# A change to a kernel

A Trainium2 kernel in raw Bass. Each change is traced through the code before it is run; then its result is given, and at the end why.

## The inputs

From the reference program:

~~~python
kernel_name = 'mk_adj_resnorm_d4_adj_64_10cda7'
~~~

The reference program's inputs, by name, type and shape:

~~~text
x: float32 [4096, 64]
adj: float32 [4096, 4096]
L0_gnn_weight: float32 [4, 64, 64]
L1_gnn_W_gat: float32 [64, 64]
L1_gnn_a_gat: float32 [128, 1]
L1_gnn_w_ih_e: float32 [192, 128]
L1_gnn_w_hh_e: float32 [192, 64]
L1_gnn_b_ih_e: float32 [192]
L1_gnn_b_hh_e: float32 [192]
L1_gnn_w_ih_n: float32 [192, 64]
L1_gnn_w_hh_n: float32 [192, 64]
L1_gnn_b_ih_n: float32 [192]
L1_gnn_b_hh_n: float32 [192]
L2_gnn_weight: float32 [64, 64]
L2_gnn_bias: float32 [64]
L3_gnn_weight: float32 [64, 64]
L3_gnn_bias: float32 [64]
~~~

## The kernel

This version passes the check below. Parts that the changes do not touch are left out, as marked.

~~~python
from contextlib import ExitStack
import numpy as np
import concourse.bass as bass
from concourse import mybir
ALU = mybir.AluOpType
ACT = mybir.ActivationFunctionType
AX_X = mybir.AxisListType.X
F32 = mybir.dt.float32
BF16 = mybir.dt.bfloat16
I16 = mybir.dt.int16
U8 = mybir.dt.uint8
P = 128
N = 4096
F = 64
NB = N // P
QC = 1024
NQ = N // QC
GB = 4
NS = NB // GB
HALF = 512
CB = QC // P
# ... lines 22 to 38 left out
def adjacency_stack(nc, adjT, x, xT, cheb_w, gatWT, gat_a2, wieT, wheT, bie, bhe, winT, whnT, bin_, bhn,
                    w2, b2, w3, b3, out):
    adj_slots = adjT.rearrange("(g k p) (q c) -> p g k q c", k=GB, p=P, c=QC)
    codes_dram = nc.dram_tensor("codes", [SLOTS, 2, P, GB * HALF], U8, kind="Internal").ap()
    ctx = ExitStack()
    with ctx:
        def sb(name, shape, dt=F32):
            return ctx.enter_context(nc.sbuf_tensor(name, shape, dt))
        def sem(name):
            return ctx.enter_context(nc.semaphore(name))
        ps = ctx.enter_context(nc.psum_tensor("ps", [P, 8, HALF], F32))
# ... lines 50 to 52 left out
        Y = sb("Y", [P, NB, F])
# ... lines 54 to 83 left out
        w3_sb = sb("w3_sb", [F, F])
# ... lines 85 to 103 left out
        mask, later = (w[:, 0:GB * HALF].bitcast(BF16).rearrange("p (t k c) -> p t k c", t=2, k=GB) for w in sets)
        xT_parts = [w[0:F, GB * HALF:2 * GB * HALF] for w in sets]
        codes = carve(2 * GB * HALF // 4).bitcast(U8).rearrange("p (t k c) -> p t k c", t=2, k=GB)
# ... lines 107 to 118 left out
        x_q = carve(CB * F).rearrange("p (c f) -> p c f", f=F)
        own = carve(GB * P).rearrange("p (k c) -> p k c", k=GB)
        gate = carve(CB * 2 * F).rearrange("p (c g f) -> p c g f", c=CB, g=2)
        small = carve(16 * 2 * CB).rearrange("p (i c n) -> p i c n", i=16, c=CB)
        code_in = carve(4 * QC, 0).bitcast(U8).rearrange("p (r h k c) -> p r h k c", r=4, h=2, k=GB)
        decay = carve(4 * QC).bitcast(I16).rearrange("p (t k c) -> p t k c", t=2, k=GB)
        support = carve(NB * F).rearrange("p (b f) -> p b f", f=F)
        assert at[0] <= 2048 * 2 + 4096 + CB * 8 * F + CB * (6 * F + 2)
        square_room = carve(CB * F, at[0] + 4096).rearrange("p (c f) -> p c f", f=F)
        h2T = carve(2 * QC, at[0] - CB * F)[0:F, :].rearrange("p (t c) -> p t c", t=2)
        MOVE = 96
        U_COLS = MOVE + 5
        KD = F + 5
        dist_region = carve(N, 0)
        UT = dist_region[0:KD, :]
        signs_w = dist_region[MOVE:MOVE + 3, 0:N // 2].bitcast(BF16)
        signs_m = dist_region[MOVE:MOVE + 3, N // 2:N].bitcast(BF16)
        VT = carve(N)[0:KD, :]
        aggT = carve(N // 2)
        logs = [turn_in[:], stage_words[:], carve(QC)]
        angles = carve(3 * QC).rearrange("p (u c) -> p u c", u=3)
        U = carve(NB * U_COLS).rearrange("p (b f) -> p b f", f=U_COLS)
        U_E, U_POS, U_NEG, U_B, U_A = range(F, F + 5)
        kc, kx = stats[:, 4, :], stats[:, 6, :]
# ... lines 143 to 149 stand in the diff
                 for i in range(2)]
        split_rest = [Y[:], support]
        def strip(quad):
            return ring[:, 2 + quad % 2].rearrange("p k (t c) -> p (k t) c", c=HALF)
        def strip_part(quad, t):
            return ring[:, 2 + quad % 2].rearrange("p k (i t c) -> p t (k i) c", i=2, t=2)[:, t]
        def own_blocks(slot, s):
            first = slot[:, 0, s * GB * P:(s * GB + 1) * P]
            return bass.AP(first.tensor, first.offset, [first.ap[0], (QC + P, GB), (1, P)])
        UNITS = NQ * (NQ + 1) // 2 * CB
        TURN_OF = (0, 1, 4, 5, 2, 3, 6, 7)
        class Unit:
            def __init__(self, n, J, I, k):
                self.n, self.J, self.I, self.k = n, J, I, k if J == I else TURN_OF[k]
                k = self.k
                self.off = J != I
                self.rows = J * CB + k
# ... lines 167 to 185 stand in the diff
            u.quad = u.place // GB
# ... lines 187 to 193 stand in the diff
                    return (quad, range(4)) if n == end + 3 else (None, ())
                if end + 3 <= n < end + 7:
                    return quad, range(n - end - 3, n - end - 2)
            return None, ()
        def unit_at(n):
            return units[n] if 0 <= n < UNITS else None
        def off_at(n):
            u = unit_at(n)
            return u if u and u.off else None
        def quarters(eng, work, settle=None):
            work(0, True)
            with eng.Fori(1, NQ) as q:
                work(q, False)
            if settle:
                settle()
        block = ctx.enter_context(nc.Block())
        loaded = [sem(f"loaded{r}") for r in range(RING)]
        load_turns = sem("load_turns")
        stage_turns = sem("stage_turns")
        turn_turns = sem("turn_turns")
        consts_in = sem("consts_in")
        x_in = sem("x_in")
        tile_in = [sem(f"tile_in{r}") for r in range(RING0)]
        xT_in = [sem(f"xT_in{i}") for i in range(2)]
# ... lines 218 to 273 left out
        sum2_copied = sem("sum2_copied")
        sum2_turned = sem("sum2_turned")
        sum2_read = sem("sum2_read")
        bias_added = sem("bias_added")
        ext_steps = sem("ext_steps")
        ext_ready = sem("ext_ready")
        rows_made = sem("rows_made")
        uv_ready = sem("uv_ready")
        ut_copied = sem("ut_copied")
        vt_copied = sem("vt_copied")
        vt_tail_copied = sem("vt_tail_copied")
        signs_copied = sem("signs_copied")
        dist_ready = sem("dist_ready")
        raised = sem("raised")
        far_added = sem("far_added")
        prod_made = sem("prod_made")
        log_made = sem("log_made")
        root_made = sem("root_made")
        inv_made = sem("inv_made")
        sum_made = sem("sum_made")
        angle_made = sem("angle_made")
        g_made = sem("g_made")
        weighted = sem("weighted")
        gathered = sem("gathered")
# ... lines 298 to 303 stand in the diff
        mirror_added = sem("mirror_added")
        moved_made = sem("moved_made")
        moved_kept = sem("moved_kept")
        points_made = sem("points_made")
        scale_steps = sem("scale_steps")
        scales_made = sem("scales_made")
        agg_turned = sem("agg_turned")
        tail_steps = sem("tail_steps")
        sums_read = sem("sums_read")
        sums_scaled = sem("sums_scaled")
        move_made = sem("move_made")
        move_squared = sem("move_squared")
        size_raised = sem("size_raised")
        size_act = sem("size_act")
        size_ready = sem("size_ready")
        far_squared = sem("far_squared")
        centred = sem("centred")
        spread_summed = sem("spread_summed")
        root_act = sem("root_act")
        rows_out = sem("rows_out")
        N_PUTS = 19
        GATE_TURNS = ((2, 1), (3, 1), (4, 0), (5, 0), (6, 0), (6, 1))
        GATE_TURNS_ACT = ((3, 0), (4, 1), (5, 1))
        G_SCORES = 10
# ... lines 328 to 332 left out
        class Tile:
            def __init__(self, t):
                self.t = t
                self.p, rest = divmod(t, SLOTS)
                self.turn, self.s = t // NS, t % NS
# ... lines 338 to 344 left out
                self.banks = 4 * (self.turn % 2)
# ... lines 346 to 348 left out
                self.rows = ((0,), (1, 2), (3,))[self.p]
# ... lines 350 to 353 left out
        for a in tiles:
# ... lines 355 to 359 left out
            if a.load:
                a.slot = min((r for r in range(RING0) if r not in kept), key=lambda r: last_use[r])
                a.after = last_use[a.slot]
                held[a.slot] = want
                in_slot[a.slot] += 1
            else:
                a.slot = held.index(want)
# ... lines 367 to 379 left out
        def _(sp):
# ... lines 381 to 387 left out
            for a in tiles:
                if not a.load:
                    continue
                if a.after >= 0:
                    wait_for_last_use(a.after)
# ... lines 393 to 434 left out
            def load_off(u):
                r = u.place // 2 % 2
                b = u.J * CB + u.k
                src = adj_slots[:, b // GB:b // GB + 1, b % GB:b % GB + 2, u.I:u.I + 1, :].rearrange(
                    "p a k b c -> p (a k) (b c)")
                sp.dma_start(ring[:, 0, 2 * r:2 * r + 2], src).then_inc(edges_in[0][r], 16)
            def load_own(u):
                src = adj_slots[:, u.rows // GB:u.rows // GB + 1, u.rows % GB, u.I:u.I + 1, :].rearrange(
                    "p a b c -> p (a b c)")
                sp.dma_start(u.edges, src).then_inc(edges_in[1][u.place % 2], 16)
            def load_strip(quad):
                J, I = units[quad_ends[quad]].J, units[quad_ends[quad]].I
                for t in range(2):
                    first = t * HALF + quad % 2 * 2 * P
                    src = adj_slots[:, I * 2:(I + 1) * 2, :, J:J + 1, first:first + 2 * P].rearrange(
                        "p g k b c -> p (g k) (b c)")
                    sp.dma_start(strip_part(quad, t), src).then_inc(strip_in[quad % 2], 16)
            sp.wait_ge(pair_used, 2 + 2 * (SLOTS - RING + 2))
            for u in own_units[0:2]:
                load_own(u)
            for u in off_units[0:4:2]:
# ... lines 456 to 459 left out
            turns = [(own_units[i - 2].n + 1, 0, i) for i in range(2, len(own_units))]
            turns += [(off_units[i - 3].n + 1, 1, i) for i in range(4, len(off_units), 2)]
            turns += [(quad_ends[q - 2] + 1, 2, q) for q in range(2, len(quad_ends))]
            for done, kind, i in sorted(turns):
                if kind == 0:
                    sp.wait_ge(gathered, done)
                    load_own(own_units[i])
                if kind == 1:
                    sp.wait_ge(gathered, done)
                    load_off(off_units[i])
                if kind == 2:
                    sp.wait_ge(mirror_weighted, 2 * GB * (i - 1))
                    load_strip(i)
        @block.gpsimd
        def _(pool):
# ... lines 475 to 528 left out
            for n in range(NQ):
                cols = slice(n * QC, (n + 1) * QC)
                pool.wait_ge(ut_copied, n + 1)
                nc.gpsimd.tensor_scalar(signs_w[:, cols], UT[F:F + 3, cols], -FAR / DIST_SCALE, None,
                                        ALU.mult).then_inc(signs_copied, 1)
                pool.wait_ge(vt_tail_copied, n + 1)
                nc.gpsimd.tensor_copy(signs_m[:, cols], VT[F:F + 3, cols]).then_inc(signs_copied, 1)
            pool.wait_ge(signs_copied, 2 * NQ)
            for u in units:
                pool.wait_ge(g_made, u.n + 1)
                if u.off:
                    pool.wait_ge(edges_in[0][u.place // 2 % 2], (u.place // 4 + 1) * 16)
                else:
                    pool.wait_ge(edges_in[1][u.place % 2], (u.place // 2 + 1) * 16)
                nc.gpsimd.tensor_tensor(u.edges, u.edges, u.angle, ALU.mult).then_inc(weighted, 1)
        @block.tensor
        def _(pe):
# ... lines 546 to 556 left out
            def att_weights():
                pe.wait_ge(first_read, 4)
                nc.tensor.matmul(ps[:, 4, 0:2], gatWT_sb[:], gat_a_sb[:], start=True, stop=True)
                nc.tensor.matmul(ps[:, 4, F:2 * F], w3_pick[:], w3_sb[:], start=True, stop=True)
# ... lines 561 to 574 left out
            def count(a):
# ... lines 576 to 578 left out
                if a.own:
                    pe.wait_ge(diag_masked, 2 * (2 * (a.turn - NQ) + a.g % 2 + 1))
                if a.s == 0:
                    if a.turn == NQ:
                        pe.wait_ge(codes_made, 2 * SLOTS)
                    else:
                        pe.wait_ge(counts_copied, a.turn - NQ)
                for k in (0, 2):
                    st, sp_ = a.s == 0 and k == 0, a.s == NS - 1 and k == 2
                    for h in range(2):
                        cols = slice(h * HALF, (h + 1) * HALF)
                        for i, of in enumerate((present[:, u, k], signs[:, u, k], present[:, u, k + 1],
                                                signs[:, u, k + 1])):
                            mm = nc.tensor.matmul(ps[i * 32:(i + 1) * 32, 6 + h, :], ones[:], of[:, cols],
                                                  start=st, stop=sp_)
                mm.then_inc(counts_made, 1)
            def turn(n):
                last = tiles[n * NS]
                pe.wait_ge(product_copied, 2 * (n + 1))
                for c in range(CB):
                    mm = nc.tensor.matmul(ps[:, last.banks + c // 4, (c % 4) * P:(c % 4 + 1) * P],
                                          turn_in[:, c * P:(c + 1) * P], turn_w[:, last.p, :], start=True, stop=True)
                mm.then_inc(turned, 1)
                if last.p == 1:
# ... lines 603 to 613 left out
            for a in tiles:
                waits_for_tile(pe, a)
                if a.s == 0 and a.turn >= 1:
                    if a.turn == 1:
                        pe.wait_ge(first_read, 5)
                    else:
                        pe.wait_ge(turn_read, a.turn - 1)
# ... lines 621 to 624 left out
                for pair in range(2):
                    for h in range(2):
                        start, stop = a.s == 0 and pair == 0, a.s == NS - 1 and pair == 1
                        cols = slice(h * HALF, (h + 1) * HALF)
                        for i in range(2):
                            k = 2 * pair + i
                            mm = nc.tensor.matmul(ps[i * F:(i + 1) * F, a.banks + h, :], rows_of(a, k),
                                                  a.room[:, k, cols], start=start, stop=stop)
                mm.then_inc(tile_multiplied, 1)
                if a.s == 0 and a.t:
                    turn(a.turn - 1)
# ... lines 636 to 646 left out
            turn(turns0 - 1)
# ... lines 648 to 656 left out
            def project(n):
# ... lines 658 to 664 left out
                for c in range(CB):
                    a, b = 4 + 2 * (c % 2), 5 + 2 * (c % 2)
                    cols = slice(c * P, (c + 1) * P)
# ... lines 668 to 670 left out
                    nc.tensor.matmul(ps[:, a, :], hT[:, cols], w_hid[:].rearrange("p g n -> p (g n)"),
                                     start=True, stop=False)
                    nc.tensor.matmul(ps[:, a, 0:3 * F], turn_in[:, cols], w_edge[:], start=False, stop=True).then_inc(
                        hid_ready, 1)
                    nc.tensor.matmul(ps[:, b, 0:6 * F], weighted_in[:, cols], w_att[:], start=True, stop=True)
                    nc.tensor.matmul(ps[:, b, 6 * F:6 * F + 2], turn_in[:, cols], w_score[:],
                                     start=True, stop=True).then_inc(att_ready, 1)
            def work(q, first):
                for s in range(NS):
                    r, t = s % RING, s % 2
                    pe.wait_ge(staged_parts, q * (2 * NS) + 2 * (s + 1))
                    for pair in range(2):
# ... lines 683 to 685 left out
                        for i in range(2):
# ... lines 687 to 689 left out
                            for h in range(2):
                                cols = slice(h * HALF, (h + 1) * HALF)
                                nc.tensor.matmul(ps[0:F, h, :], stage_f[:, t, k, 0:F], ring[:, r, k, cols],
                                                 start=start, stop=stop)
                                nc.tensor.matmul(ps[F:P, h, :], stage_f[:, t, k, 0:F], negs[:, pair, i, cols],
                                                 start=start, stop=stop)
                                for m in range(3):
                                    part = stage_b[:, t, k, m * F:(m + 1) * F]
                                    nc.tensor.matmul(ps[0:F, 2 + h, :], part, more[:, pair, i, cols],
                                                     start=start and m == 0, stop=stop and m == 2)
                                    mm = nc.tensor.matmul(ps[F:P, 2 + h, :], part, less[:, pair, i, cols],
# ... lines 701 to 732 left out
            def work(q, first):
                for s in range(NS):
# ... lines 735 to 741 left out
                    for k in range(GB):
                        for h in range(2):
                            w = decay[:, t, k, h * HALF:(h + 1) * HALF].bitcast(BF16)
                            nc.tensor.matmul(ps[:, h, :], parts[:, s * GB + k, 0:2 * F], w,
                                             start=s == 0 and k == 0, stop=False)
                    for k in (0, 2):
                        for h in range(2):
                            for i in range(2):
                                w = decay[:, t, k + i, h * HALF:(h + 1) * HALF].bitcast(BF16)
                                mm = nc.tensor.matmul(ps[i * F:(i + 1) * F, h, :], parts[:, s * GB + k + i, 2 * F:3 * F], w,
                                                      start=False, stop=s == NS - 1 and k == 2)
                    mm.then_inc(decay_used, 1)
                    if s == 1 and not first:
                        fold_sums(q)
            quarters(pe, work, lambda: fold_sums(NQ))
            pe.wait_ge(sum2_read, NQ + 1)
            def turn_nodes(n):
                pe.wait_ge(ext_ready, n + 1)
                if n >= 2:
                    pe.wait_ge(ut_copied, n - 1)
                    pe.wait_ge(vt_copied, n - 1)
                    pe.wait_ge(vt_tail_copied, n - 1)
                for c in range(CB):
                    bank = 4 + 2 * (n % 2) + c // 4
                    mm = nc.tensor.transpose(ps[0:U_COLS, bank, (c % 4) * P:(c % 4 + 1) * P], U[:, n * CB + c, :],
# ... lines 767 to 773 stand in the diff
                if u.n >= 2:
                    pe.wait_ge(sum_made, u.n - 1)
                for h in range(2):
                    cols = slice(u.I * QC + h * HALF, u.I * QC + (h + 1) * HALF)
                    mm = nc.tensor.matmul(ps[:, u.banks + h, :], UT[:, u.rows * P:(u.rows + 1) * P], VT[:, cols],
                                          start=True, stop=True)
                mm.then_inc(dist_ready, 1)
            def push_apart(u):
                if u.first:
                    pe.wait_ge(signs_copied, 2 * (u.I + 1))
                pe.wait_ge(prod_made, u.n + 1)
                for h in range(2):
                    cols = slice(u.I * QC + h * HALF, u.I * QC + (h + 1) * HALF)
                    mm = nc.tensor.matmul(ps[:, u.banks + h, :], signs_w[:, u.rows * P:(u.rows + 1) * P],
# ... lines 788 to 827 stand in the diff
                                              folded[quad % 2][c // 4][:, c % 4, t * 2 * P:(t + 1) * 2 * P],
                                              start=c == 0, stop=c == CB - 1)
                if i == 3:
                    mm.then_inc(mirrored, 1)
            turn_nodes(0)
            turn_nodes(1)
            distances(units[0])
            turn_nodes(2)
            turn_nodes(3)
            pe.wait_ge(ut_copied, NQ)
            pe.wait_ge(vt_copied, NQ)
            pe.wait_ge(vt_tail_copied, NQ)
            for n in range(LAST_PERIOD):
                if unit_at(n):
                    push_apart(units[n])
                if unit_at(n + 1):
                    distances(units[n + 1])
                if 1 <= n < 1 + NQ:
                    move_x(n - 1)
                if unit_at(n - 2):
                    gather(units[n - 2])
                if off_at(n - 2):
                    turn_g(units[n - 2], 1)
                quad, parts_now = products_at(n)
                for i in parts_now:
                    mirror_products(quad, i)
# ... lines 854 to 860 stand in the diff
                    for h in range(2):
                        cols = slice(n * HALF + j * P, n * HALF + (j + 1) * P)
                        mm = nc.tensor.matmul(ps[:, 2 * n + h, j * P:(j + 1) * P], aggT[h * F:(h + 1) * F, cols],
                                              spread[h * F:(h + 1) * F, :], start=True, stop=True)
                mm.then_inc(agg_turned, 1)
        def copy_product(act, n):
            last = tiles[n * NS]
            act.wait_ge(tile_multiplied, (n + 1) * NS)
            if n:
                act.wait_ge(turned, n)
            nc.scalar.activation(turn_in[:, HALF:QC], ps[:, last.banks + 1, :], ACT.Copy).then_inc(product_copied, 1)
        def split_act(act, i, src, ready):
            for t in range(NQ + 2):
                for m in range(3):
                    n = t - m
                    if 0 <= n < NQ:
                        blocks = slice(n * CB, (n + 1) * CB)
                        if m == 0:
                            act.wait_ge(ready, n + 1)
                        else:
                            act.wait_ge(rest_made[i][m - 1], n + 1)
                        rest = (split_rest[i] if m else src)[:, blocks, :]
                        nc.scalar.activation(parts[:, blocks, m * F:(m + 1) * F], rest, ACT.Copy).then_inc(
                            part_made[i][m], 1)
# ... lines 885 to 888 left out
        def _(act):
# ... lines 890 to 906 left out
            put(w3_sb[:], w3)
# ... lines 908 to 937 left out
            for a in tiles:
                if a.s == 0 and a.t:
                    copy_product(act, a.turn - 1)
                    if tiles[a.t - 1].p == 1:
                        copy_counts(a.turn - 1 - NQ)
# ... lines 943 to 953 left out
            def copy_sums(n):
                act.wait_ge(pair_used, n * (2 * NS) + 2)
                act.wait_ge(att_ready, (n - 1) * CB + 1)
                nc.scalar.activation(turn_in[:, HALF:QC], ps[:, 3, :], ACT.Copy).then_inc(sums_copied, 1)
                nc.scalar.activation(weighted_in[:, HALF:QC], ps[:, 1, :], ACT.Copy).then_inc(sums_copied, 1)
# ... lines 959 to 980 left out
            def sign_work(q, first):
                for s in range(NS):
# ... lines 983 to 985 left out
                    for pair in range(2):
# ... lines 987 to 993 left out
                        if (s, pair) in GATE_TURNS_ACT and not first:
                            gate_part(q, GATE_TURNS_ACT.index((s, pair)))
# ... lines 996 to 1016 left out
            def copy_sums2(n):
                act.wait_ge(decay_used, n * NS)
                act.wait_ge(sum2_turned, n)
                nc.scalar.activation(turn_in[:, HALF:QC], ps[:, 1, :], ACT.Copy).then_inc(sum2_copied, 1)
# ... lines 1021 to 1032 left out
            def copy_nodes(n):
                act.wait_ge(uv_ready, n + 1)
                cols = slice(n * QC, (n + 1) * QC)
                banks = ps[:, 4 + 2 * (n % 2):6 + 2 * (n % 2), :]
                nc.scalar.activation(UT[:, cols], banks[0:KD], ACT.Copy, scale=-2.0 * DIST_SCALE).then_inc(
                    ut_copied, 1)
                nc.scalar.activation(VT[F:KD, cols], banks[MOVE:U_COLS], ACT.Copy).then_inc(vt_tail_copied, 1)
# ... lines 1040 to 1047 left out
            raise_dist(units[0])
            copy_nodes(2)
            copy_nodes(3)
            for n in range(LAST_PERIOD):
# ... lines 1052 to 1057 left out
                if u:
                    act.wait_ge(prod_made, u.n + 1)
                    nc.scalar.activation(u.log, u.log, ACT.Ln, bias=TINY_PROD, scale=1.0).then_inc(log_made, 1)
                    if u.n >= 3:
                        act.wait_ge(weighted, u.n - 2)
                        w = units[u.n - 3]
                        if w.off:
                            act.wait_ge(g_turned, 2 * w.offs + 2)
                    act.wait_ge(log_made, u.n + 1)
                    nc.scalar.activation(u.angle, u.log, ACT.Exp, scale=0.5).then_inc(root_made, 1)
                if unit_at(n + 1):
                    raise_dist(units[n + 1])
# ... lines 1070 to 1131 left out
        def _(dve):
# ... lines 1133 to 1140 left out
            def norm_sums(l, n, squares):
# ... lines 1142 to 1147 left out
                rows = Y[:, blocks, :]
                step(V.tensor_reduce(stats[:, 0, blocks], rows, AX_X, ALU.add))
                step(V.tensor_scalar(stats[:, 1, blocks], stats[:, 0, blocks], 1.0 / F, None, ALU.mult))
                step(V.tensor_tensor(rows, rows, stats[:, 1, blocks].unsqueeze(2).broadcast_to([P, CB, F]),
                                     ALU.subtract))
                step(V.tensor_tensor(squares, rows, rows, ALU.mult))
                step(V.tensor_reduce(stats[:, 2, blocks], squares, AX_X, ALU.add))
                assert count[0] == NORM_SUMS
            def norm_scale(l):
                step = steps_on(norm_steps[l], NQ * NORM_SUMS)
                step(V.tensor_scalar(stats[:, 3, :], stats[:, 2, :], 1.0 / F, EPS, ALU.mult, ALU.add))
# ... lines 1159 to 1169 left out
            def make_weights():
# ... lines 1171 to 1178 left out
                for g in range(2):
                    V.memset(w_hid[0:F, g, 2 * F:3 * F], 0.0)
                    b_in, b_hid = bias_tmp[F:F + 1, 2 * g, :], bias_tmp[F:F + 1, 2 * g + 1, :]
                    V.tensor_tensor(w_hid[F:F + 1, g, 0:2 * F], b_in[:, 0:2 * F], b_hid[:, 0:2 * F], ALU.add)
# ... lines 1183 to 1188 left out
            def read_first(n):
                dve.wait_ge(first_ready, n + 1)
                V.tensor_tensor(Y[:, n * 8:(n + 1) * 8, :], ps[:, 4 + n % 2, :].rearrange("p (c f) -> p c f", f=F),
                                X[:, n * 8:(n + 1) * 8, :], ALU.add).then_inc(first_read, 1)
# ... lines 1193 to 1201 left out
            def copy_product_dve(n):
                last = tiles[n * NS]
# ... lines 1204 to 1206 left out
                V.tensor_copy(turn_in[:, 0:HALF], ps[:, last.banks, :]).then_inc(product_copied, 1)
            def read_turned(n):
                last = tiles[n * NS]
                dve.wait_ge(turned, n + 1)
                turned_rows = ps[:, last.banks:last.banks + 2, :].rearrange("p a (c f) -> p (a c) f", f=2 * F)
                if last.p == 0:
                    V.tensor_copy(T1[:, last.blocks, :], turned_rows[:, :, 0:F])
                if last.p == 1:
                    V.scalar_tensor_tensor(T2[:, last.blocks, :], turned_rows[:, :, 0:F], 2.0, X[:, last.blocks, :],
# ... lines 1216 to 1220 left out
                V.tensor_tensor(Y[:, last.blocks, :], turned_rows[:, :, F:2 * F], Y[:, last.blocks, :],
                                ALU.add).then_inc(turn_read, 1)
                if last.p == 1:
                    dve.wait_ge(counts_turned, n - NQ + 1)
                    V.tensor_copy(degrees[:, last.blocks, :],
                                  ps[:, 2, 0:2 * CB].rearrange("p (c n) -> p c n", n=2)).then_inc(counts_read, 1)
                if last.p == 2:
                    dve.wait_ge(turn_read, n + 1)
                    norm_sums(0, last.q + 1, T1[:, last.blocks, :])
            rows_added = [0]
            def add_rows(a, k):
# ... lines 1232 to 1236 left out
                else:
                    ins = V.tensor_tensor(row_sum[:, a.q, :], row_sum[:, a.q, :], edges, ALU.add)
                ins.then_inc(row_added, 1)
                rows_added[0] += 1
            def make_masks(a):
# ... lines 1242 to 1246 left out
                first = a.half * HALF
                V.tensor_scalar(mask[:, u], a.room[:, :, first:first + HALF], 0.0, None, ALU.not_equal).then_inc(
# ... lines 1249 to 1251 left out
                add_rows(a, a.rows[0])
                dve.wait_ge(row_added, rows_added[0])
                dve.sem_inc(tile_masked, 1)
                for j in range(GB):
# ... lines 1256 to 1260 left out
                    V.tensor_tensor(later[:, u, j], later[:, t_seen, (j - 1) % GB], mask[:, t_seen, k_seen],
                                    ALU.add).then_inc(later_made, 1)
            def make_presence(a):
# ... lines 1264 to 1269 left out
                for k in a.rows:
# ... lines 1271 to 1281 left out
            for a in tiles:
# ... lines 1283 to 1294 left out
                if a.s == 0 and a.t:
                    copy_product_dve(a.turn - 1)
                if a.s == 1 and a.turn:
                    read_turned(a.turn - 1)
# ... lines 1299 to 1317 left out
            def copy_sums(n):
                dve.wait_ge(pair_used, n * (2 * NS) + 2)
                dve.wait_ge(att_ready, (n - 1) * CB + 1)
                V.tensor_copy(turn_in[:, 0:HALF], ps[:, 2, :]).then_inc(sums_copied, 1)
                V.tensor_copy(weighted_in[:, 0:HALF], ps[:, 0, :]).then_inc(sums_copied, 1)
# ... lines 1323 to 1327 left out
            def gate_part(n, i):
# ... lines 1329 to 1339 left out
                if i == 0:
# ... lines 1341 to 1344 left out
                    step(V.tensor_scalar(present, present, NEG_INF, -NEG_INF, ALU.mult, ALU.add))
                    step(V.tensor_tensor(e, e, present, ALU.add))
# ... lines 1347 to 1349 left out
                    step(V.tensor_scalar(top[:, :, 1], top[:, :, 0], -1.0, -NEG_INF, ALU.mult, ALU.add))
                    assert count[0] == G_SCORES
                if i == 1:
                    step(V.tensor_reduce(z[:, :, 0], num, AX_X, ALU.add))
                    step(V.tensor_scalar(z[:, :, 0], z[:, :, 0], -1.0, float(N), ALU.mult, ALU.add))
# ... lines 1355 to 1357 left out
                    step(V.tensor_reduce(z[:, :, 1], wt, AX_X, ALU.add))
                    step(V.tensor_tensor(z[:, :, 0], z[:, :, 0], z[:, :, 1], ALU.add))
# ... lines 1360 to 1367 left out
                if i == 2:
                    step(V.tensor_tensor(att[:, :, 0:3 * F], att[:, :, 0:3 * F], att[:, :, 3 * F:6 * F], ALU.add))
                    dve.wait_ge(hid_read, n * CB)
                    step(V.tensor_tensor(hid[:, :, 1, 0:3 * F], hid[:, :, 1, 0:3 * F], att[:, :, 0:3 * F], ALU.add))
                    assert count[0] == G_SUMS
                if i == 3:
                    dve.wait_ge(gate_act, (n - 1) * 4 + 3)
                    step(V.tensor_scalar(rz, rz, 0.5, 0.5, ALU.mult, ALU.add))
                    step(V.tensor_tensor(gate, reset, new_hid, ALU.mult))
                    step(V.tensor_tensor(gate, gate, new_in, ALU.add))
                    assert count[0] == G_NEW
                if i == 4:
# ... lines 1380 to 1383 left out
                    step(V.tensor_tensor(gate, gate, new_hid, ALU.add))
                    step(V.tensor_tensor(gate[:, :, 0, :], gate[:, :, 0, :], gate[:, :, 1, :], ALU.add))
# ... lines 1386 to 1388 left out
                    V.tensor_tensor(Y[:, blocks, :], gate[:, :, 0, :], x_q, ALU.add).then_inc(layer1_sum, 1)
# ... lines 1390 to 1392 left out
            def sign_work(q, first):
                for s in range(NS):
                    r = s % RING
                    dve.wait_ge(loaded[r], loads(3, q, s) * 16)
                    if s < 2:
# ... lines 1398 to 1402 left out
                        V.tensor_reduce(diag[:, bass.ds(q * CB + s * GB, GB)], own, AX_X, ALU.add).then_inc(
# ... lines 1404 to 1408 left out
                    for pair in range(2):
# ... lines 1410 to 1420 left out
                        if (s, pair) in GATE_TURNS and not first:
                            gate_part(q, GATE_TURNS.index((s, pair)))
# ... lines 1423 to 1430 left out
            def copy_sums2(n):
                dve.wait_ge(decay_used, n * NS)
                dve.wait_ge(sum2_turned, n)
                V.tensor_copy(turn_in[:, 0:HALF], ps[:, 0, :]).then_inc(sum2_copied, 1)
            def read_sums2(n):
                dve.wait_ge(sum2_turned, n + 1)
                blocks = bass.ds((n - 1) * CB, CB)
                V.tensor_tensor(Y[:, blocks, :], ps[:, 4, :].rearrange("p (c f) -> p c f", f=F), X[:, blocks, :],
                                ALU.add).then_inc(sum2_read, 1)
                dve.wait_ge(sum2_read, n + 1)
                V.tensor_tensor(Y[:, blocks, :], Y[:, blocks, :], b2_sb[:].unsqueeze(1).broadcast_to([P, CB, F]),
                                ALU.add).then_inc(bias_added, 1)
# ... lines 1443 to 1466 left out
            step(V.tensor_scalar(gap, norm2, -1.0, 1.0, ALU.mult, ALU.add))
# ... lines 1468 to 1472 left out
            step(V.tensor_tensor(U[:, :, U_B], norm2, inv_gap, ALU.mult))
            step(V.tensor_tensor(U[:, :, U_E], U[:, :, U_B], inv_gap, ALU.add))
            step(V.tensor_scalar(U[:, :, U_POS], gap, 0.0, None, ALU.is_ge))
            step(V.tensor_scalar(U[:, :, U_NEG], gap, 0.0, None, ALU.is_lt))
            step(V.tensor_scalar(U[:, :, MOVE + 1], U[:, :, U_NEG], 0.5, None, ALU.mult))
            step(V.tensor_scalar(U[:, :, MOVE + 2], U[:, :, U_POS], 0.5, None, ALU.mult))
            step(V.tensor_scalar(U[:, :, MOVE + 3:MOVE + 4], inv_gap.unsqueeze(2), -0.5, None, ALU.mult))
            step(V.tensor_scalar(U[:, :, MOVE + 4], U[:, :, U_B], -0.5, None, ALU.mult))
            for n in range(NQ):
                blocks = slice(n * CB, (n + 1) * CB)
                V.tensor_tensor(U[:, blocks, 0:F], Y[:, blocks, :],
                                row_scale[:, blocks].unsqueeze(2).broadcast_to([P, CB, F]),
                                ALU.mult).then_inc(ext_ready, 1)
            def copy_nodes(n):
                dve.wait_ge(vt_tail_copied, n + 1)
                banks = ps[:, 4 + 2 * (n % 2):6 + 2 * (n % 2), :]
                V.tensor_copy(VT[0:F, n * QC:(n + 1) * QC], banks[0:F]).then_inc(vt_copied, 1)
            def multiply(u):
                dve.wait_ge(raised, u.n + 1)
                V.scalar_tensor_tensor(u.log, ps[:, u.banks:u.banks + 2, :].rearrange("p h c -> p (h c)"), 0.0, u.log,
                                       ALU.max, ALU.mult).then_inc(prod_made, 1)
            def mirror_weights(u, h):
                dve.wait_ge(g_turned, 2 * u.offs + h + 1)
                if u.place % GB == 0 and h == 0:
# ... lines 1497 to 1519 stand in the diff
                V.tensor_tensor(points[:, blocks, 0:F - 1], U[:, blocks, 1:F],
                                U[:, blocks, 0:1].broadcast_to([P, CB, F - 1]), ALU.subtract).then_inc(points_made, 1)
                V.tensor_copy(points[:, blocks, F - 1:F], U[:, blocks, U_E:U_E + 1]).then_inc(points_made, 1)
            def make_scales():
                step = steps_on(scale_steps)
                step(V.tensor_scalar(kx, edge_sum[:], 1e-8, None, ALU.max))
                step(V.reciprocal(stats[:, 0, :], kx))
                step(V.tensor_scalar(kx, gap, MIN_NORM, -0.5, ALU.max, ALU.mult))
                step(V.tensor_tensor(kx, kx, stats[:, 0, :], ALU.mult))
# ... lines 1529 to 1534 stand in the diff
            multiply(units[0])
            copy_nodes(2)
            copy_nodes(3)
# ... lines 1538 to 1544 stand in the diff
                if v:
                    dve.wait_ge(angle_made, v.n + 1)
                    dve.wait_ge(inv_made, v.n + 1)
                    V.scalar_tensor_tensor(v.angle, v.angle, ANGLE_CLIP, v.log, ALU.min, ALU.mult).then_inc(g_made, 1)
                if off_at(n - 2):
                    mirror_weights(units[n - 2], 0)
                u = unit_at(n)
                if u:
                    dve.wait_ge(root_made, u.n + 1)
                    dve.wait_ge(far_added, u.n + 1)
                    V.scalar_tensor_tensor(u.angle, ps[:, u.banks:u.banks + 2, :].rearrange("p h c -> p (h c)"), 0.0,
                                           u.angle, ALU.max, ALU.add).then_inc(sum_made, 1)
                if unit_at(n + 1):
                    multiply(units[n + 1])
                if 2 <= n < 2 + NQ:
                    norm_rows(2, n - 2)
                if 3 <= n < 3 + NQ:
                    keep_moved(n - 3)
                if n in POINTS_AT:
                    make_points(POINTS_AT.index(n) + 1)
                if n == POINTS_AT[-1] + 2:
                    make_scales()
# ... lines 1567 to 1573 stand in the diff
            step = steps_on(tail_steps)
            move, room = rooms
            def move_rows(n):
                blocks = slice(n * CB, (n + 1) * CB)
                sums = ps[:, 2 * n:2 * n + 2, :].rearrange("p h (c f) -> p (h c) f", f=2 * F)[:, :, 0:F]
                dve.wait_ge(agg_turned, n + 1)
                step(V.tensor_tensor(room[:, blocks, 0:F - 1], X[:, blocks, 1:F], sums[:, :, 0:F - 1], ALU.mult))
                step(V.tensor_scalar(room[:, blocks, F - 1:F], sums[:, :, F - 1:F], -0.5, None, ALU.mult))
                dve.sem_inc(sums_read, 1)
                step(V.tensor_reduce(stats[:, 0, blocks], room[:, blocks, :], AX_X, ALU.add))
                step(V.tensor_tensor(stats[:, 0, blocks], stats[:, 0, blocks], kx[:, blocks], ALU.mult))
                for b in range(n * CB, (n + 1) * CB):
                    ins = V.scalar_tensor_tensor(move[:, b, :], x_moved[:, b, :], stats[:, 0, b:b + 1], b3_sb[:],
                                                 ALU.mult, ALU.add)
                step(ins)
                dve.wait_ge(sums_scaled, n + 1)
                V.tensor_tensor(move[:, blocks, :], move[:, blocks, :], Y[:, blocks, :], ALU.add).then_inc(move_made, 1)
            def sum_move(n):
                blocks = slice(n * CB, (n + 1) * CB)
                dve.wait_ge(move_squared, n + 1)
                step(V.tensor_reduce(stats[:, 1, blocks], room[:, blocks, :], AX_X, ALU.add))
                if n % 2:
                    two = slice((n - 1) * CB, (n + 1) * CB)
                    V.tensor_scalar(stats[:, 1, two], stats[:, 1, two], TINY_SIZE, None, ALU.max).then_inc(
                        size_raised, 1)
            def move_size(i):
# ... lines 1600 to 1604 left out
                step(V.tensor_scalar(ratio, ratio, -0.5, 1.5, ALU.mult, ALU.add))
                step(V.tensor_tensor(inv, inv, ratio, ALU.mult))
                V.tensor_tensor(size2, size2, inv, ALU.mult).then_inc(size_ready, 1)
            def move_scale(i):
# ... lines 1609 to 1611 left out
                step(V.tensor_scalar(ratio, e, 1.0, None, ALU.add))
                step(V.reciprocal(ratio, ratio))
                step(V.tensor_scalar(e, e, -1.0, 1.0, ALU.mult, ALU.add))
                step(V.tensor_tensor(ratio, ratio, e, ALU.mult))
                step(V.tensor_tensor(ratio, ratio, stats[:, 2, two], ALU.mult))
            def add_rows3(n):
                blocks = slice(n * CB, (n + 1) * CB)
                dve.wait_ge(move_made, n + 1)
                for b in range(n * CB, (n + 1) * CB):
                    ins = V.scalar_tensor_tensor(Y[:, b, :], move[:, b, :], stats[:, 5, b:b + 1], X[:, b, :],
                                                 ALU.mult, ALU.add)
                step(ins)
                step(V.tensor_reduce(stats[:, 9, blocks], Y[:, blocks, :], AX_X, ALU.add))
# ... lines 1625 to 1628 left out
            def sum_spread(n):
                blocks = slice(n * CB, (n + 1) * CB)
                dve.wait_ge(far_squared, n + 1)
                V.tensor_reduce(stats[:, 7, blocks], room[:, blocks, :], AX_X, ALU.add).then_inc(spread_summed, 1)
# ... lines 1633 to 1659 left out
def lay_out(x, adj, L0_gnn_weight, L1_gnn_W_gat, L1_gnn_a_gat, L1_gnn_w_ih_e, L1_gnn_w_hh_e, L1_gnn_b_ih_e,
            L1_gnn_b_hh_e, L1_gnn_w_ih_n, L1_gnn_w_hh_n, L1_gnn_b_ih_n, L1_gnn_b_hh_n, L2_gnn_weight, L2_gnn_bias,
            L3_gnn_weight, L3_gnn_bias):
    def turn(a):
# ... lines 1664 to 1668 left out
    return {
        "adjT": turn(adj), "x": nodes(x), "xT": turn(x),
        "cheb_w": np.ascontiguousarray(L0_gnn_weight),
        "gatWT": turn(L1_gnn_W_gat), "gat_a2": turn(np.asarray(L1_gnn_a_gat).reshape(2, F)),
        "wieT": turn(L1_gnn_w_ih_e), "wheT": turn(L1_gnn_w_hh_e), "bie": row(L1_gnn_b_ih_e), "bhe": row(L1_gnn_b_hh_e),
        "winT": turn(L1_gnn_w_ih_n), "whnT": turn(L1_gnn_w_hh_n), "bin": row(L1_gnn_b_ih_n), "bhn": row(L1_gnn_b_hh_n),
# ... lines 1675 to 1677 left out
def kernel(**inputs):
# ... lines 1679 to 1682 left out
    aps = [nc.dram_tensor(k, a.shape, mybir.dt.from_np(a.dtype), kind="ExternalInput").ap()
           for k, a in arrays.items()]
    out = nc.dram_tensor("out_nodes", (P, NB, F), F32, kind="ExternalOutput").ap()
# ... lines 1686 to 1688 left out
~~~

## The check

Each version is built for the chip and then run in the instruction-level simulator with its race detector on. The run must end, and the outputs must be finite and agree with the reference within bounds. A version can fail by a data race, a semaphore race, a deadlock, NaN or inf, wrong values, a read of memory that it has not written, or a refusal by the build. The simulator fills memory that was never written with NaN and refuses most reads of bytes that still belong to an earlier tile.

## Change 1, to the kernel above

~~~diff
--- before.py
+++ after.py
@@ -143,7 +143,7 @@
         fold_lo = Y[:].rearrange("p b f -> p (b f)").rearrange("p (i c) -> p i c", c=HALF)
         fold_hi = carve(4 * HALF).rearrange("p (i c) -> p i c", c=HALF)
         fold_odd = carve(8 * HALF).rearrange("p (i c) -> p i c", c=HALF)
-        folded = [(fold_lo, fold_hi), (fold_odd[:, 0:4, :], fold_odd[:, 4:8, :])]
+        folded = [(fold_odd[:, 0:4, :], fold_odd[:, 4:8, :]), (fold_lo, fold_hi)]
         x_moved = carve(NB * F).rearrange("p (b f) -> p b f", f=F)
         points = ring[:, 1, 2:4, :].rearrange("p k c -> p (k c)").rearrange("p (b f) -> p b f", f=F)
         rooms = [fold_odd[:, 4 * i:4 * i + 4, :].rearrange("p i c -> p (i c)").rearrange("p (b f) -> p b f", f=F)
@@ -167,19 +167,29 @@
                 self.log = logs[n % 3]
                 self.angle = angles[:, n % 3, :]
                 self.banks = 2 * (n % 2)
-        units = []
-        off_units, own_units = [], []
-        for I in range(NQ):
-            for turn in range(CB):
-                for J, k in [divmod(turn * I + i, CB) for i in range(I)] + [(I, turn)]:
-                    u = Unit(len(units), J, I, k)
-                    stream = off_units if u.off else own_units
-                    u.place = len(stream)
-                    stream.append(u)
-                    units.append(u)
+        off_left = [(J, I, k) for I in range(NQ) for J in range(I) for k in range(CB)]
+        own_left = [(I, I, k) for I in range(NQ) for k in range(CB)]
+        units, off_units, own_units = [], [], []
+        for five in range(UNITS // 5):
+            for kind in "OODOD" if five < UNITS // 5 - 1 else "OOODD":
+                left, stream = (off_left, off_units) if kind == "O" else (own_left, own_units)
+                u = Unit(len(units), *left.pop(0))
+                u.place = len(stream)
+                stream.append(u)
+                units.append(u)
+        for stream in (off_units, own_units):
+            for u, before, after in zip(stream, [None] + stream, stream[1:] + [None]):
+                u.first = not before or before.I != u.I
+                u.last = not after or after.I != u.I
+        ends = [u for u in units if u.last]
+        for stream in (off_units, own_units):
+            done = 0
+            for u in stream:
+                u.kept_before = done
+                if u.last:
+                    done = ends.index(u) + 1
         for u in units:
-            u.first = u.n == 0 or units[u.n - 1].I != u.I
-            u.last = u.n == UNITS - 1 or units[u.n + 1].I != u.I
+            u.sums = 4 if u.off else 5
             u.edges = ring[:, 0, u.place % 4, :] if u.off else ring[:, 1, u.place % 2, :]
         for u in off_units:
             u.offs = u.place
@@ -187,7 +197,7 @@
             u.cols = slice(u.place % GB * P, (u.place % GB + 1) * P)
         quad_ends = [u.n for u in off_units if u.place % GB == GB - 1]
         LAST_PERIOD = UNITS + 3
-        POINTS_AT = [CB - 1] + [u.n + 2 for u in own_units[CB:CB + 2]]
+        POINTS_AT = [1, 8, 11]
         def products_at(n):
             for quad, end in enumerate(quad_ends):
                 if end == quad_ends[-1]:
@@ -298,6 +308,7 @@
         g_turned = sem("g_turned")
         mirror_weighted = sem("mirror_weighted")
         mirrored = sem("mirrored")
+        sums_cleared = sem("sums_cleared")
         direct_added = sem("direct_added")
         edges_in = [[sem(f"edges_in{i}_{r}") for r in range(2)] for i in range(2)]
         strip_in = [sem(f"strip_in{r}") for r in range(2)]
@@ -767,7 +778,7 @@
                                              ident[:])
                 mm.then_inc(uv_ready, 1)
             def distances(u):
-                if u.first:
+                if u.n == 0:
                     pe.wait_ge(ut_copied, u.I + 1)
                     pe.wait_ge(vt_copied, u.I + 1)
                     pe.wait_ge(vt_tail_copied, u.I + 1)
@@ -788,40 +799,40 @@
                                           signs_m[:, cols], start=False, stop=True, skip_group_check=True)
                 mm.then_inc(far_added, 1)
             def move_x(n):
-                if n >= 2:
-                    pe.wait_ge(moved_kept, n - 1)
+                if n:
+                    pe.wait_ge(moved_kept, n)
                 for c in range(CB):
                     b = n * CB + c
-                    mm = nc.tensor.matmul(ps[:, 5 + n % 2, c * F:(c + 1) * F], UT[0:F, b * P:(b + 1) * P], w3_sb[:],
+                    mm = nc.tensor.matmul(ps[:, 7, c * F:(c + 1) * F], UT[0:F, b * P:(b + 1) * P], w3_sb[:],
                                           start=True, stop=True)
                 mm.then_inc(moved_made, 1)
             def turn_g(u, h):
                 if h == 0:
                     pe.wait_ge(g_made, u.n + 1)
-                if u.offs:
-                    pe.wait_ge(mirror_weighted, 2 * u.offs - 1 + h)
-                else:
-                    pe.wait_ge(moved_kept, NQ)
+                if u.offs or h:
+                    pe.wait_ge(mirror_weighted, 2 * u.offs + h)
                 for c in range(GB):
-                    mm = nc.tensor.transpose(ps[:, 5 + h, c * P:(c + 1) * P],
+                    mm = nc.tensor.transpose(ps[:, 6, c * P:(c + 1) * P],
                                              u.angle[:, (h * GB + c) * P:(h * GB + c + 1) * P], ident[:])
                 mm.then_inc(g_turned, 1)
             def gather(u):
                 pe.wait_ge(weighted, u.n + 1)
-                if u.first:
-                    pe.wait_ge(points_made, 2 * (u.I + 1))
-                if u.first and u.I:
-                    pe.wait_ge(direct_added, u.I)
+                pe.wait_ge(points_made, 2 * (u.J + 1))
+                if u.first and u.kept_before:
+                    pe.wait_ge(direct_added, u.kept_before)
                 for h in range(2):
-                    mm = nc.tensor.matmul(ps[h * F:(h + 1) * F, 4, :], points[:, u.rows, :],
+                    mm = nc.tensor.matmul(ps[h * F:(h + 1) * F, u.sums, :], points[:, u.rows, :],
                                           u.edges[:, h * HALF:(h + 1) * HALF], start=u.first, stop=u.last)
                 mm.then_inc(gathered, 1)
             def mirror_products(quad, i):
                 u = units[quad_ends[quad]]
                 if i == 0:
+                    pe.wait_ge(points_made, 2 * (u.I + 1))
                     pe.wait_ge(mirror_weighted, 2 * GB * (quad + 1))
                     if quad:
                         pe.wait_ge(mirror_added, quad)
+                    else:
+                        pe.wait_ge(moved_kept, NQ)
                 for c in (2 * i, 2 * i + 1):
                     for t in range(2):
                         mm = nc.tensor.matmul(ps[t * F:(t + 1) * F, 7, 0:2 * P], points[:, u.I * CB + c, :],
@@ -854,7 +865,7 @@
                 if off_at(n - 1):
                     turn_g(units[n - 1], 0)
             pe.wait_ge(sum_made, UNITS)
-            pe.wait_ge(direct_added, NQ)
+            pe.wait_ge(direct_added, len(ends))
             pe.wait_ge(mirror_added, len(quad_ends))
             for n in range(NQ):
                 for j in range(GB):
@@ -1497,23 +1508,31 @@
                     dve.wait_ge(strip_in[u.quad % 2], (u.quad // 2 + 1) * 32)
                     if u.quad >= 2:
                         dve.wait_ge(mirrored, u.quad - 1)
-                V.tensor_tensor(folded[u.quad % 2][h][:, :, u.cols], ps[:, 5 + h, :].rearrange("p (b c) -> p b c", c=P),
+                V.tensor_tensor(folded[u.quad % 2][h][:, :, u.cols], ps[:, 6, :].rearrange("p (b c) -> p b c", c=P),
                                 strip(u.quad)[:, h * GB:(h + 1) * GB, u.cols], ALU.mult).then_inc(mirror_weighted, 1)
-            def keep_direct(u):
+            sums_added = [0, 0]
+            def wait_for_sums():
+                dve.wait_ge(sums_cleared, 1)
+                for added, times in zip((direct_added, mirror_added), sums_added):
+                    if times:
+                        dve.wait_ge(added, times)
+            def add_direct(u):
                 dve.wait_ge(gathered, u.n + 1)
-                V.tensor_copy(aggT[:, u.I * HALF:(u.I + 1) * HALF], ps[:, 4, :]).then_inc(direct_added, 1)
+                wait_for_sums()
+                sums = aggT[:, u.I * HALF:(u.I + 1) * HALF]
+                V.tensor_tensor(sums, sums, ps[:, u.sums, :], ALU.add).then_inc(direct_added, 1)
+                sums_added[0] += 1
             def add_mirror(quad, u):
                 dve.wait_ge(mirrored, quad + 1)
-                dve.wait_ge(direct_added, u.J + 1)
-                if quad:
-                    dve.wait_ge(mirror_added, quad)
+                wait_for_sums()
                 first = u.J * HALF + quad % 2 * 2 * P
-                V.tensor_tensor(aggT[:, first:first + 2 * P], aggT[:, first:first + 2 * P], ps[:, 7, 0:2 * P],
-                                ALU.add).then_inc(mirror_added, 1)
+                sums = aggT[:, first:first + 2 * P]
+                V.tensor_tensor(sums, sums, ps[:, 7, 0:2 * P], ALU.add).then_inc(mirror_added, 1)
+                sums_added[1] += 1
             def keep_moved(n):
                 dve.wait_ge(moved_made, n + 1)
                 V.tensor_copy(x_moved[:, n * CB:(n + 1) * CB, :].rearrange("p c f -> p (c f)"),
-                              ps[:, 5 + n % 2, :]).then_inc(moved_kept, 1)
+                              ps[:, 7, :]).then_inc(moved_kept, 1)
             def make_points(n):
                 blocks = slice(n * CB, (n + 1) * CB)
                 dve.wait_ge(ext_ready, n + 1)
@@ -1529,6 +1548,7 @@
                 step(V.tensor_tensor(kc, kx, inv_gap, ALU.mult))
                 step(V.tensor_tensor(kc, kc, gap, ALU.mult))
                 V.tensor_scalar(kc, kc, -DIST_SCALE, None, ALU.mult).then_inc(scales_made, 1)
+            V.memset(aggT[:], 0.0).then_inc(sums_cleared, 1)
             make_points(0)
             copy_nodes(0)
             copy_nodes(1)
@@ -1538,7 +1558,7 @@
             for n in range(LAST_PERIOD):
                 v = unit_at(n - 3)
                 if v and v.last:
-                    keep_direct(v)
+                    add_direct(v)
                 if n - 7 in quad_ends[:-1]:
                     add_mirror(quad_ends.index(n - 7), units[n - 7])
                 v = unit_at(n - 1)
@@ -1567,7 +1587,7 @@
                 if off_at(n - 2):
                     mirror_weights(units[n - 2], 1)
             add_mirror(len(quad_ends) - 1, units[quad_ends[-1]])
-            dve.wait_ge(direct_added, NQ)
+            dve.wait_ge(direct_added, len(ends))
             dve.wait_ge(mirror_added, len(quad_ends))
             dve.wait_ge(normed[2], NQ)
             dve.wait_ge(scales_made, 1)
~~~

### Trace

1. The hunks, in order.
- `folded`: even quads now use `fold_odd`, odd quads use `(fold_lo, fold_hi)`; `fold_lo` is `Y`.
- Units: the order becomes a pattern `"OODOD"`; `first`/`last` are set per stream; `ends`, `kept_before` and `u.sums` (bank 4 for off, 5 for own) are new.
- `POINTS_AT` becomes `[1, 8, 11]`.
- `sums_cleared` is a new semaphore.
- `distances`: the wait on `ut_copied`, `vt_copied`, `vt_tail_copied` applies only at `u.n == 0`.
- `move_x`: bank 7 only, waiting `moved_kept >= n` from n = 1. `turn_g`: bank 6 only, with waits on `mirror_weighted`. `gather`: bank `u.sums`, waits on `points_made` and `direct_added`. `mirror_products`: waits on `points_made`, and `moved_kept` for quad 0.
- The tail waits for `direct_added` become `len(ends)`, on the tensor and vector queues.
- Vector side: `mirror_weights` reads bank 6; `add_direct` replaces `keep_direct`; `add_mirror` uses `wait_for_sums`; `keep_moved` reads bank 7; `aggT` gets a memset.

2. Unit counts. `UNITS = 4 * 5 // 2 * 8 = 80`, so 16 fives. Fifteen give 45 O and 30 D; the last `"OOODD"` gives 3 and 2. The totals of 48 and 32 equal the lengths of `off_left` (8 + 16 + 24) and `own_left` (4 × 8). No pop from an empty list occurs. The first units are n = 0 off, 1 off, 2 own, 3 off, 4 own. Off units therefore start at n = 0, whereas before the first eight units were own.

3. `ends` and `kept_before`. There are three off ends and four own ends, so `len(ends)` is 7. Off place 7 is n = 11 and off place 8 is n = 13. `add_direct` runs at vector period 14, and `gather(units[13])` at tensor period 15 waits for it. That order can advance.

4. Quads. Off place p lies at n = 5·(p // 3) + (0, 1, 3), with (0, 1, 2) in the last five, so the ends are 5, 11, 18, 25 and so on, with the last at 77 and the one before at 71. The product windows end+3 to end+6 do not overlap. The last quad runs at n = 80, inside `LAST_PERIOD = 83`. `add_mirror` for an earlier quad comes at end+7, at most the next end + 1, ahead of that next quad's first product at its end + 3.

5. `distances` drops waits for later columns. Before the period loop the tensor queue itself has `pe.wait_ge(ut_copied, NQ)` and the matching two waits for `vt_copied` and `vt_tail_copied`. Only `distances(units[0])` runs earlier. Its I is 1 now, since `off_left[0]` is (0, 1, 0), so it waits for 2; `turn_nodes(0)` and `turn_nodes(1)` are issued before it. This one closes on those lines.

6. `turn_g` on one bank. For off unit u, half 0 is issued at the end of tensor period u+1 and half 1 in tensor period u+2. Half 1 waits for `mirror_weighted >= 2*offs + 1`, which `mirror_weights(u, 0)` gives in vector period u+2 after `g_turned >= 2*offs + 1`. Alone, this pair alternates: turn, read, turn, read. What stands around it on both queues needs the same care, above all in the first periods where `move_x` is interleaved.

7. `move_x` on one bank, run by hand. The tensor loop has `if 1 <= n < 1 + NQ: move_x(n - 1)`, so `move_x(0)` is in period 1 and `move_x(1)` in period 2. The changed wait is `if n: pe.wait_ge(moved_kept, n)`, so `move_x(1)` waits for `moved_kept >= 1`. The only increment is in `keep_moved`, and the vector loop calls it under `if 3 <= n < 3 + NQ: keep_moved(n - 3)`. The first increment is therefore in vector period 3. Can vector reach period 3 while tensor stands in period 2?

8. Vector period 2. `off_at(n - 2)` is `units[0]`, which is off with `offs` 0.
- `mirror_weights(units[0], 0)` waits for `g_turned >= 1`. `turn_g(units[0], 0)` is issued at the end of tensor period 1 by `if off_at(n - 1): turn_g(units[n - 1], 0)`. Its wait is skipped, as `u.offs or h` is false, so this value arrives once `g_made` is 1.
- `mirror_weights(units[0], 1)` closes the period and waits `dve.wait_ge(g_turned, 2 * u.offs + h + 1)`, that is 2.

9. The increment that brings `g_turned` to 2 is `turn_g(units[0], 1)`. In tensor period 2 the order is `push_apart(units[2])`, `distances(units[3])`, `move_x(1)`, `gather(units[0])`, then `turn_g(units[0], 1)`. So `turn_g(units[0], 1)` stands behind `move_x(1)` on the tensor queue. The Trainium skill's tensor page says matmuls start and complete in program order, and only weight loads are pulled ahead, so this transpose cannot overtake the blocked wait.

10. The cycle closes. Tensor at `move_x(1)` waits for `moved_kept` 1; that comes from vector period 3. Vector at the end of period 2 waits for `g_turned` 2; that comes from tensor after `move_x(1)`. Could another line raise either semaphore? The printed increments are only `mm.then_inc(g_turned, 1)` in `turn_g` and `.then_inc(moved_kept, 1)` in `keep_moved`, and both loop bodies around these calls are printed. No schedule escapes.

11. Why the earlier version did not meet it: `move_x` waited only from n = 2, for `n - 1`, over two banks, so `move_x(2)` in tensor period 3 needed `keep_moved(0)` in vector period 3. No off unit stood in the first eight, so vector had no turned halves to wait for there.

12. Remaining places. `aggT` is cleared before `make_points(0)`, and `wait_for_sums` waits on `sums_cleared`; `add_direct` has one PSUM operand, which is legal for the vector engine. Points for block J are awaited by `gather` as `2 * (u.J + 1)`. For unit 0 that is 2, given by `make_points(0)` before the loop. The swap moves quad 0 off `Y`, which `norm_rows(2, ...)` uses in periods 2 to 5; the first odd-quad write is for place 4, n = 6, in vector period 8. Whether the norm's scratch overlaps `fold_odd` is in left-out lines and is not guessed at.

13. Weighing. The cycle between `move_x(1)` and `mirror_weights(units[0], 1)` is certain and met in the third period of the last layer. No printed line shows a build refusal or an earlier race. The forecast is a deadlock, with tensor stuck on `moved_kept >= 1` and vector on `g_turned >= 2`.

Verdict before the run: it deadlocks (chance of passing: 3 in 100).

### Result

The version deadlocked.

~~~text
DeadlockException: Deadlock detected!
simulate(): machine quiescent with 38 timeline(s) still parked — deadlock:
  Core 0: PE waits for DVE, DVE waits for PE.
  The program has branches, so an instruction said to be still to come may never run.
  Core 0: PE is stuck at I-5735 (Matmult, kernel.py:806): moved_kept (Sem228) is 0 and must be >= 1. DVE I-12022 (TensorCopy, kernel.py:1534) would add 1, but comes 8 instructions after I-1200
~~~

## Trying a fix

Step 10 found it. PE's stuck wait on `moved_kept`, 0 of 1, is `move_x(1)`; DVE I-12022 is `keep_moved(0)`. The DVE wait is cut off, likely `g_turned` for 2. A repair must issue `move_x(1)` after `turn_g(units[0], 1)`: each `move_x` goes one tensor period later.

~~~diff
--- before.py
+++ after.py
@@ -854,6 +854,6 @@
                 if unit_at(n + 1):
                     distances(units[n + 1])
-                if 1 <= n < 1 + NQ:
-                    move_x(n - 1)
+                if 2 <= n < 2 + NQ:
+                    move_x(n - 2)
                 if unit_at(n - 2):
                     gather(units[n - 2])
~~~

`move_x(1)` now stands in tensor period 3, after `turn_g(units[0], 1)`, so vector can finish period 2 and reach `keep_moved(0)` in period 3. The later pairs advance likewise: `move_x(3)` in tensor period 5 needs `keep_moved(2)` in vector period 5. Bank 7 is free by `mirror_products` in period 8. The risk left is a fault that the deadlock hid, such as scratch in left-out lines that overlaps `fold_odd` or `aggT`. Chance of passing: 85 in 100.

The patched version passed the check.

The run confirms that moving `move_x` one tensor period later removes the deadlock in the simulator; the patched version was not run on a chip. This cures the fault and keeps the rest of the change; each of the four `move_x` calls comes one tensor period later. "A repair must issue `move_x(1)` after `turn_g(units[0], 1)`" is too strong: by the printed lines, each `keep_moved` one vector period earlier, with `keep_moved(0)` in period 2 ahead of `mirror_weights(units[0], 1)`, also breaks the cycle, untested here. Nor is that order enough alone: at the very end of tensor period 2, `move_x(1)` would still stand ahead of `push_apart(units[3])`, whose `far_added` vector awaits in period 3 before `keep_moved(0)`.

## Why change 1 failed

The rule comes from the code: no engine may stand at a wait ahead of the increment that the other engine needs before it can answer. A chip would hang too: the Trainium skill's debugging page lists unsatisfiable semaphore waits among the usual causes. Before the change, `move_x(1)` had a second bank and no wait, and the eight leading own units gave vector no turned half to wait for. With one bank those units alone would not have sufficed: by the printed lines, vector's wait on `far_added` for `units[3]`, ahead of `keep_moved(0)`, would have closed a like cycle.

The trace in hindsight. The forecast was right, and by the true cause; steps 7 to 10 decided it. Recounted: 48 off and 32 own units, seven ends, quad ends 5, 11, 18 and 25 first and 71 and 77 last, and place 4 at n = 6. The message confirms the tensor half; it does not print the DVE wait, so that half rests on the code and on the patched run, which ended. Step 12 left open whether the norm's scratch overlaps `fold_odd`, as the lines are left out; the patched version keeps that layout, so the check met no fault there, which says nothing about the chip.

To carry over. When a wait is tightened, as when a double buffer becomes a single one, or work is reordered across queues, run the periods concerned by hand: for each wait touched, check that the other engine's increment is issued before any wait that needs something queued behind the wait touched.
